# A change to a kernel

A Trainium2 kernel in raw Bass. Each change is traced through the code before it is run; then its result is given, and at the end why.

## The inputs

The reference program's inputs, by name, type and shape:

~~~text
x: float32 [8, 256, 256]
ctx_1024: float32 [8, 256, 256]
mask_1x1xSxS2_ik0: int32 [1, 1, 256, 256]
L0_attn_Wq: float32 [256, 256]
L0_attn_bq: float32 [256]
L0_attn_Wk: float32 [256, 256]
L0_attn_bk: float32 [256]
L0_attn_Wv: float32 [256, 256]
L0_attn_bv: float32 [256]
L0_attn_Wo: float32 [256, 256]
L0_attn_bo: float32 [256]
L0_xattn_Wv: float32 [256, 256]
L0_xattn_bv: float32 [256]
L0_xattn_Wk: float32 [256, 256]
L0_xattn_bk: float32 [256]
L0_xattn_Wq: float32 [256, 256]
L0_xattn_bq: float32 [256]
L0_xattn_Wo: float32 [256, 256]
L0_xattn_bo: float32 [256]
L0_ffn_Wg: float32 [256, 8]
L0_ffn_W1: float32 [8, 256, 1024]
L0_ffn_b1: float32 [8, 1024]
L0_ffn_W2: float32 [8, 1024, 256]
L0_ffn_b2: float32 [8, 256]
~~~

## The kernel

This version passes the check below. Parts that the changes do not touch are left out, as marked.

~~~python
from contextlib import ExitStack
from functools import partial
import concourse.bass as bass
from concourse import mybir
F32 = mybir.dt.float32
F32R = mybir.dt.float32r
BF16 = mybir.dt.bfloat16
I32 = mybir.dt.int32
U32 = mybir.dt.uint32
ALU = mybir.AluOpType
ACT = mybir.ActivationFunctionType
AX = mybir.AxisListType
P = 128
NB = 8
S = 256
# ... lines 16 to 40 left out
class Step:
# ... lines 42 to 48 left out
    def inside(self, count):
        return not isinstance(self.v, int) or 0 <= self.v < count
LAST_BATCH = Step((NB - 1) // 2, (NB - 1) % 2)
def pipeline(eng, count, lag, body, first):
    for n in range(first):
        body(Step(n // 2, n % 2))
    pairs = (count - first) // 2
# ... lines 56 to 58 left out
    for n in range(first + 2 * pairs, count + lag):
        body(Step(n // 2, n % 2))
def wait_count(eng, sem, count, apart):
    if apart is not None and not isinstance(count, int):
        register, passed = apart
        eng.reg_mov(register, count)
        count = eng.snap(register)
        eng.wait_ge(passed, 16)
    eng.wait_ge(sem, count)
# ... lines 68 to 72 left out
    def wait(self, eng, step, k=None, apart=None):
# ... lines 74 to 82 left out
    def wait(self, eng, step, apart=None):
# ... lines 84 to 96 left out
def sem(core, name):
    return core.ctx.enter_context(core.nc.semaphore(name))
def event(core, name, per=1):
    return Event(sem(core, name), per)
def dma_event(core, name, per=1):
    return ParityDma([sem(core, f"{name}{i}") for i in range(2)], per)
def run(core):
    nc, t = core.nc, core.t
    core.psum = [core.ctx.enter_context(nc.psum_tensor(f"bank{i}", [P, 512], F32)) for i in range(8)]
    top = nc.sbuf_usable_end
    core.base = (nc.sbuf_base + 63) // 64 * 64
    core.cursor = core.base
    core.top = top
# ... lines 110 to 119 left out
    for name, (engine, setup, finish) in programs.items():
        @engine
        def _(eng, name=name, setup=setup, finish=finish):
# ... lines 123 to 129 left out
def buffer(core, name, free, dt=F32, parts=P):
# ... lines 131 to 149 left out
    core.cursor = place(NE - 3)
    plan_even_stacks(core)
    assert core.cursor <= place(NE - EARLY)
    core.cursor = places
    plan_odd_stacks(core)
    assert core.cursor <= place(NE - 3)
    core.cursor = zone
    plan_late_experts(core, late_end)
    assert core.cursor <= places
    core.cursor = places
    core.experts_w = buffer(core, "experts_w", [NE * PLACE])
def plan_shared(core):
    sb = partial(buffer, core)
    core.ident = sb("ident", [P])
    core.ones = sb("ones", [P])
    core.x2 = sb("x2", [TT, D])
    core.logits = sb("logits", [TT, NE])
    core.gate_w = sb("gate_w", [KT, NE])
    core.top8 = sb("top8", [TT, 8])
    core.idx8 = sb("idx8", [TT, 8], U32)
    core.tile_expert = sb("tile_expert", [MAX_TILES + 1], I32)
    core.tile_loads = sb("tile_loads", [MAX_TILES + 1], I32)
    core.tile_col = sb("tile_col", [MAX_TILES + 1], I32)
    core.stats = sb("stats", [3, KT, 6])
    core.moments = sb("moments", [3, KT, 2])
    core.rstd = sb("rstd", [3, KT])
    core.minus_half = sb("minus_half", [KT])
    core.neg_ksq = sb("neg_ksq", [KT])
    core.r_den = sb("r_den", [KT])
    core.bias_col = {k: sb("bias_" + "_".join(k), [KT])
# ... lines 180 to 182 left out
    core.w = {}
    core.tr_hi, core.tr_lo = [None] * 3, [None] * 3
    core.tr_hi[2], core.tr_lo[2] = sb("tr_hi2", [KT, S], F32R), sb("tr_lo2", [KT, S], F32R)
    core.w["xattn", "Wo"] = (sb("xattnWoh", [KT, D], F32R), sb("xattnWol", [KT, D], F32R))
    core.xn_ffn = sb("xn_ffn", [KT, D])
    core.xf_t = sb("xf_t", [KT, S])
def plan_early(core):
    sb = partial(buffer, core)
    core.neg_half = sb("neg_half", [P])
    for i in range(2):
        core.tr_hi[i], core.tr_lo[i] = sb(f"tr_hi{i}", [KT, S], F32R), sb(f"tr_lo{i}", [KT, S], F32R)
    for n in ("q", "p"):
        core.hi[n], core.lo[n] = sb(n + "_hi", [KT, S], F32R), sb(n + "_lo", [KT, S], F32R)
# ... lines 196 to 199 left out
    core.bias_row = {k: sb("bias_" + "_".join(k), [D])
# ... lines 201 to 203 left out
    core.q_stack, core.k_stack, core.v_aug = ([sb(f"{n}0", shape, dt), None] for n, shape, dt in (
        ("q_stack", [KT, H // KT, S], F32R), ("k_stack", [H // KT, S], F32R), ("v_aug", [KT, H, 32], F32)))
    core.hi["k"], core.lo["k"] = sb("k_hi", [KT, S], F32R), sb("k_lo", [KT, S], F32R)
def plan_odd_stacks(core):
    sb = partial(buffer, core)
    core.q_stack[1] = sb("q_stack1", [KT, H // KT, S], F32R)
    core.k_stack[1] = sb("k_stack1", [H // KT, S], F32R)
    core.v_aug[1] = sb("v_aug1", [KT, H, 32])
    core.exp_ring = sb("exp_ring", [8, 2, S])
    core.heads_t = sb("heads_t", [4, S])
    core.heads = sb("heads", [KT, D])
    core.value_bias = core.heads[:, 0, :].rearrange("p (m n) -> p m n", m=KT)
    core.ident_bf = sb("ident_bf", [P], BF16)
    core.mask_q = sb("mask_q", [KT, S], BF16)
    core.mask_k = sb("mask_k", [KT, S], BF16)
    core.max_hi = sb("max_hi", [S], F32R)
    core.max_lo = sb("max_lo", [S], F32R)
    core.one_rows = core.max_hi[0:1, :]
    core.row_max = sb("row_max", [KT, H])
    core.r_heads = sb("r_heads", [KT, H])
    for n in ("cq", "ck"):
        core.hi[n], core.lo[n] = sb(n + "_hi", [KT, S], F32R), sb(n + "_lo", [KT, S], F32R)
    core.ctx_in = sb("ctx_in", [KT, D])
    core.xn = sb("xn", [KT, D])
    core.xn_cross = sb("xn_cross", [KT, D])
    core.x1 = sb("x1", [KT, D])
    core.full = sb("full", [KT, S])
    core.mask_int = core.full[:, :, :].bitcast(I32)
    core.q_sq, core.k_sq = sb("q_sq", [KT, S]), sb("k_sq", [KT, S])
    core.prob = sb("prob", [KT, S])
def plan_late_experts(core, late_end):
    sb = partial(buffer, core)
    core.hid_t = [sb(f"hid_t{i}", [FT, P]) for i in range(2)]
    core.y = [sb(f"y{i}", [D]) for i in range(2)]
    start = core.cursor
    row_hot, tile_vals = sb("row_hot", [count(1), P], F32R), sb("tile_vals", [count(1), 3, *col_shape(1)], F32R)
    end, core.cursor = core.cursor, start
    core.filler = sb("filler", [2, NE // 2, P])
    assert core.cursor <= end
    core.cursor = start + KT * S * 4
    assert core.cursor == late_end
    core.b1_rows = sb("b1_rows", [P])
    core.cursor = end
    core.b1_cols = sb("b1_cols", [NE * FT])
    core.b2_row = sb("b2_row", [NE * D])
    core.slots_in = [sb(f"slots_in{i}", [D]) for i in range(2)]
    core.slots_t = [sb(f"slots_t{i}", [KT, P]) for i in range(2)]
    core.b1_tile = [sb(f"b1_tile{i}", [FT]) for i in range(2)]
    core.gather_now = [sb(f"gather_now{i}", [1], U32) for i in range(2)]
    core.scatter_now = [sb(f"scatter_now{i}", [1], U32) for i in range(2)]
    core.iota_f = sb("iota_f", [P])
    core.iota_p = sb("iota_p", [TT], I32)
    core.token_f = sb("token_f", [TT])
    core.strict = sb("strict", [P])
    core.choice = sb("choice", [TT, 2])
    core.onehot = sb("onehot", [2, TT, NE])
    core.both = sb("both", [TT, NE])
    start = core.cursor
    core.totals = sb("totals", [TT, NE])
    core.within = sb("within", [TT, NE])
    core.running = [sb(f"running{i}", [TT, NE]) for i in range(2)]
    end, core.cursor = core.cursor, start
    core.cmp_tiles = sb("cmp_tiles", [LAST, NE - 1])
    core.jumps = sb("jumps", [LAST, NE - 1])
    assert core.cursor <= end
    core.cursor = start
    core.tmp = sb("tmp", [3, COLS[1] + 1])
    assert core.cursor <= end
    core.cursor = start
    core.iota_i = sb("iota_i", [P], I32)
    core.cursor = end
    core.rank = sb("rank", [TT, NE])
    core.picked = sb("picked", [2, TT, NE])
    core.slot = sb("slot", [2, TT])
    core.slot_int, core.tile_int, core.row_int = (sb(n, [2, TT], I32) for n in ("slot_int", "tile_int", "row_int"))
    core.slot_tile = sb("slot_tile", [2, TT])
    core.slot_row = sb("slot_row", [2, TT])
    core.first_count = sb("first_count", [NE])
    core.cmp_count = sb("cmp_count", [NE, 16])
    core.own_tiles = sb("own_tiles", [NE])
    core.tiles_of = [sb(f"tiles_of{i}", [NE]) for i in range(2)]
    core.taken_to = sb("taken_to", [NE])
    core.taken = sb("taken", [NE])
    core.jump = sb("jump", [NE])
    core.expert_f = sb("expert_f", [LAST])
    core.loads_f = sb("loads_f", [LAST])
    core.col_f = sb("col_f", [LAST])
    core.delta = sb("delta", [TT])
# ... lines 292 to 295 left out
    core.local_hot = [sb(f"local_hot{g}", [count(g), LOCAL[g]]) for g in range(2)]
    core.local_vals = [sb(f"local_vals{g}", [3, count(g), LOCAL[g]]) for g in range(2)]
# ... lines 298 to 308 left out
    core.row_hot = ([sb(f"row_hot{i}", [count(0), P], F32R) for i in range(2)], [row_hot])
    core.tile_vals = ([sb(f"tile_vals{i}", [count(0), 3, *col_shape(0)], F32R) for i in range(2)], [tile_vals])
    assert core.cursor <= end
    core.cursor = end
def count(g):
# ... lines 314 to 355 left out
def setup_sync(core, e):
# ... lines 357 to 360 left out
    for i, (m, n) in enumerate(WEIGHTS):
        loads(core, e, raw_weight(core, i), t[f"L0_{m}_{n}"].rearrange("(k p) n -> p k n", p=P),
                   E[("weights", "weights_value", "weights_cross", "weights_last")[i // 2]])
def setup_constants(core, e):
# ... lines 365 to 367 left out
    for (m, n), dst in core.bias_row.items():
        row = t[f"L0_{m}_{n}"].rearrange("(a n) -> a n", a=1)
        loads(core, e, dst[:, :], row.partition_broadcast(P), sem)
    loads(core, e, core.gate_w[:, :, :], t["L0_ffn_Wg"].rearrange("(k p) n -> p k n", p=P), sem)
def bias_columns(core, e, key, sem):
    (m, n), dst = key, core.bias_col[key]
    with core.nc.allow_non_contiguous_dma("256 bias values, one per partition"):
        for k in range(KT):
            if m == "xattn":
                col = core.t[f"L0_{m}_{n}"].rearrange("(i c d o) -> c d i o", c=KT, d=HD, o=1)[k]
            else:
                col = core.t[f"L0_{m}_{n}"][k * P:(k + 1) * P].rearrange("(p o) -> p o", o=1)
# ... lines 380 to 393 left out
def setup_scalar(core, e):
# ... lines 395 to 400 left out
    e.activation(core.mask_k[:, :, :], core.psum[7][:, :], ACT.Copy).then_inc(E["masks_ready"], 1)
def setup_gpsimd(core, e):
# ... lines 403 to 411 left out
    e.tensor_copy(core.ident_bf[:, :], core.ident[:, :]).then_inc(pool, 1)
# ... lines 413 to 429 left out
                        .to_broadcast([1, H // KT, S])).then_inc(E["prior_pool"], 16)
    for p in range(2):
        e.memset(core.q_stack[p][:, :, :, :].bitcast(F32), 0.0).then_inc(E["stacks_zero"], 1)
def setup_vector(core, e):
    E = core.E
    e.wait_ge(E["mask_in"], 16)
    e.tensor_scalar(core.mask_q[:, :, :], core.mask_int, 0.0, MASKED, ALU.is_equal, ALU.mult)\
        .then_inc(E["neg_mask"], 1)
def setup_tensor(core, e):
    E = core.E
    e.wait_ge(E["const_pool"], 11)
    e.wait_ge(E["neg_mask"], 1)
    for kt in range(KT):
        for qt in range(KT):
            mm = e.matmul(core.psum[7][:, kt * S + qt * P:kt * S + (qt + 1) * P],
                          core.mask_q[:, qt, kt * P:(kt + 1) * P], core.ident_bf[:, :], start=True, stop=True)
    mm.then_inc(E["neg_mask"], 1)
def split_weights(core, name, e, first, count, loads_sem, loads_count):
    E, pieces = core.E, weight_pieces(core)
    if name == "scalar":
        e.wait_ge(E[loads_sem], loads_count)
    for i in range(first, first + count):
        raw, hi, lo = pieces[i]
        if name == "scalar":
            e.activation(hi, raw, ACT.Copy).then_inc(E["weights_split"], 1)
        elif name == "vector":
            e.wait_ge(E["weights_split"], i + 1)
            e.tensor_tensor(lo, raw, hi.bitcast(F32), ALU.subtract).then_inc(E["const_vec"], 1)
    if name == "tensor" and first == 0:
        e.wait_ge(E["const_vec"], count)
def setup_over(core, e):
    E = core.E
    e.wait_ge(E["prior_pool"], 64)
    e.wait_ge(E["value_ones"], 2)
    e.wait_ge(E["consts_in"], 16 * 10)
def combine_values(core, name, e, part):
    E = core.E
    raw_v, raw_o = (raw_weight(core, WEIGHTS.index(("attn", n))) for n in ("Wv", "Wo"))
    value_t = core.heads_t[:, 0:KT, :]
    hi, lo = core.w["attn", "Wvo"]
    if name == "tensor":
        if part == 0:
            e.wait_ge(E["weights_value"], 32)
            e.wait_ge(E["masks_ready"], 1)
            for m in range(KT):
                for k in range(KT):
                    mm = e.transpose(core.psum[7][:, m * D + k * P:m * D + (k + 1) * P],
                                     raw_v[:, k, m * P:(m + 1) * P], core.ident[:, :])
            mm.then_inc(E["value_t"], 1)
        elif part == 1:
            e.wait_ge(E["value_t_copied"], 1)
            for k in range(KT):
                for m in range(KT):
                    mm = e.matmul(core.psum[3][:, k * D:(k + 1) * D], value_t[:, m, k * P:(k + 1) * P],
                                  raw_o[:, m, :], start=m == 0, stop=m == KT - 1)
            mm.then_inc(E["value_product"], 1)
        else:
            e.wait_ge(E["value_bias"], KT)
            for m in range(KT):
                mm = e.matmul(core.psum[4][:, 0:D], core.value_bias[:, m, :], raw_o[:, m, :],
                              start=m == 0, stop=m == KT - 1)
            mm.then_inc(E["bias_product"], 1)
            e.wait_ge(E["value_lo"], 1)
    elif name == "scalar":
        if part == 0:
            e.wait_ge(E["value_t"], 1)
            e.activation(value_t, core.psum[7][:, :], ACT.Copy).then_inc(E["value_t_copied"], 1)
        elif part == 1:
            e.wait_ge(E["value_product"], 1)
            e.activation(hi[:, :, :], core.psum[3][:, :], ACT.Copy).then_inc(E["value_hi"], 1)
    elif name == "vector":
        if part == 1:
            e.wait_ge(E["value_hi"], 1)
            e.tensor_tensor(lo[:, :, :], core.psum[3][:, :], hi[:, :, :].bitcast(F32), ALU.subtract)\
                .then_inc(E["value_lo"], 1)
            e.wait_ge(E["consts_in"], 16 * 10)
            for m in range(KT):
                e.tensor_scalar(core.value_bias[:, m, :], core.ones[:, :], core.bias_col["attn", "bv"][:, m:m + 1],
                                None, ALU.mult).then_inc(E["value_bias"], 1)
        elif part == 2:
# ... lines 510 to 518 stand in the diff
    if name != "gpsimd":
        at(-1, st_normalise, 0)
    split_weights(core, name, eng, 0, 2, "weights", 16 * 2)
    at(-1, st_transpose, "xnT")
    combine_values(core, name, eng, 0)
    split_weights(core, name, eng, 2, 4, "weights_cross", 16 * 2)
    if name == "scalar":
        eng.wait_ge(core.E["consts_first"], 16 * 4)
    at(-1, st_project, "k")
    at(-1, st_project, "q")
    combine_values(core, name, eng, 1)
    at(-1, st_key_norms)
# ... lines 531 to 536 stand in the diff
def attention(core, name, eng, it):
    def at(lag, fn, *args):
        b = it.back(lag)
        if b.inside(NB):
            fn(core, name, eng, b, it, *args)
    def scores(lag, *tiles):
        for n in tiles:
            at(lag, st_scores, n)
    def exps(lag, *tiles):
        for n in tiles:
            at(lag, st_exps, n)
    if name == "sync":
        if it.v == 1:
            for x in range(EARLY):
                load_expert(core, eng, x, core.E["experts_in"])
        if it.v >= 0:
            at(0, st_project, "ck")
            at(0, st_project, "cq")
        at(-1, st_normalise, 0)
        if it.v == -1:
            setup_constants(core, eng)
            core.e["p_q"].wait(eng, it.back(-1))
            rows = core.t["x"].rearrange("b (t p) d -> p (b t) d", p=P)
            loads(core, eng, core.x2[:, 2 * KT:, :], rows[:, 2 * KT:, :], core.E["x_rest"])
        at(3, st_output)
        at(3, st_normalise, 2)
        at(1, st_maxima)
        if it.v == NB:
            experts_sync(core, eng)
        elif it.v == NB + 1:
            experts_rest_sync(core, eng)
        return
    choosing, placing = it.v == NB, it.v == NB + 1
    if it.v == -1:
        first_iteration(core, name, eng, it)
        return
    if it.v > 0:
        at(0, st_rbf)
    elif name in ("tensor", "scalar"):
        setup_over(core, eng)
    at(-1, st_moments, 0)
    scores(1, 3)
    at(3, st_output)
    exps(2, 0, 1)
    at(0, st_rbf_split)
    at(3, st_moments, 2)
    if choosing and name == "gpsimd":
        routing_gpsimd(core, eng)
    if choosing and name == "vector":
        memory_over(core, eng)
        routing_choice(core, eng, 0)
    if placing and name == "vector":
# ... lines 589 to 594 stand in the diff
        table_product(core, eng, 0, 0)
    at(2, st_weighted, 0)
    exps(2, 7)
    at(0, st_moments, 1)
    exps(2, 8, 9)
    at(0, st_normalise, 1)
    exps(2, 10)
    if choosing and name == "tensor":
        prefix_product(core, eng, 0)
    if placing and name == "tensor":
# ... lines 605 to 610 stand in the diff
    at(2, st_weighted, 1)
    exps(2, 12)
    if placing and name == "tensor":
        table_product(core, eng, 0, 2)
    at(-1, st_normalise, 0)
    exps(2, 13, 14, 15)
    at(3, st_normalise, 2)
    if choosing and name == "scalar":
        routing_exp(core, eng, 0)
    if choosing and name == "vector":
        routing_counts(core, eng, 0)
        first_tiles(core, eng)
    if placing and name == "tensor":
        table_product(core, eng, 0, 3)
        b1_transpose(core, eng)
    if placing and name == "vector":
        routing_table(core, eng, 0, 2)
# ... lines 628 to 635 stand in the diff
    at(-1, st_project, "k")
    scores(1, 10, 11)
    at(-1, st_project, "q")
    at(-1, st_value)
    at(-1, st_key_norms)
    at(2, st_weighted, 3)
    scores(1, 12, 13)
    at(3, st_router_transpose)
# ... lines 644 to 649 stand in the diff
    scores(0, 0, 1, 2)
    if choosing and name == "vector":
        routing_slots(core, eng, 0)
        routing_table(core, eng, 0, 0)
def bank_free(eng, b, *readers):
    for event, back, k in readers:
        if b.back(back).inside(NB):
            event.wait(eng, b.back(back), k)
            return
def st_moments(core, name, eng, b, it, n):
    stats, eps_done, rstd_done, done = (core.e[f"ln{n}{x}"] for x in ("_stats", "_eps", "_rstd", ""))
    if name == "vector":
        src = core.x1[:, :, :] if n == 1 else x2_of(core, b)
        if n == 0:
            if isinstance(b.v, int) and b.v < 2:
                eng.wait_ge(core.E[f"x_first{b.v}"], 16)
            else:
                eng.wait_ge(core.E["x_rest"], 16)
        elif n == 1:
            core.e["x1"].wait(eng, b, apart=core.apart)
        else:
            core.e["x2"].wait(eng, b, apart=core.apart)
        for t in range(KT):
            stats.at(eng.bn_stats(core.stats[:, n, t, :], src[:, t, :]))
        for t in range(KT):
            stats.wait(eng, b, t, apart=core.apart)
            stats.at(eng.bn_aggr(core.moments[:, n, t, :], core.stats[:, n, t, :]))
    elif name == "gpsimd":
        stats.wait(eng, b, apart=core.apart)
        eps_done.at(eng.tensor_scalar(core.rstd[:, n, :], core.moments[:, n, :, 1], EPS, None, ALU.add))
        eps_done.wait(eng, b)
        rstd_done.at(eng.tensor_tensor(core.rstd[:, n, :], core.rstd[:, n, :], core.minus_half[:, :], ALU.pow))
def st_normalise(core, name, eng, b, it, n):
    rstd_done, done = core.e[f"ln{n}_rstd"], core.e[f"ln{n}"]
    if name == "vector":
        src = core.x1[:, :, :] if n == 1 else x2_of(core, b)
        dst = (core.xn, core.xn_cross, core.xn_ffn)[n]
        rstd_done.wait(eng, b)
        if n == 0:
            core.e["p_xnT"].wait(eng, b.back(1))
        elif n == 1:
            core.e["p_xcT"].wait(eng, b.back(1))
        else:
            core.e["p_xfT"].wait(eng, b.back(1))
            core.xn_stored.wait(eng, b.back(1))
        for t in range(KT):
            done.at(eng.tensor_scalar(dst[:, t, :], src[:, t, :], core.moments[:, n, t, 0:1],
                                      core.rstd[:, n, t:t + 1], ALU.subtract, ALU.mult))
    elif name == "gpsimd" and n == 0:
        bias = core.bias_row["attn", "bo"][:, :].rearrange("p (o n) -> p o n", o=1).to_broadcast([P, KT, D])
        done.wait(eng, b)
        if isinstance(b.v, int) and b.v == 0:
            eng.wait_ge(core.E["output_bias"], 1)
        core.e["xb"].at(eng.tensor_tensor(x2_of(core, b), x2_of(core, b), bias, ALU.add))
    elif name == "sync" and n == 0:
        core.e["p_ctxT"].wait(eng, b.back(1), apart=core.apart)
        rows = core.t["ctx_1024"].rearrange("b (t p) d -> b p t d", p=P)
        core.ctx_loaded.at(eng.dma_start(core.ctx_in[:, :, :], rows[b.v]), b)
    elif name == "sync" and n == 2:
        store_normalised(core, eng, b)
def store_normalised(core, eng, b):
    core.e["ln2"].wait(eng, b, apart=core.apart)
    rows = core.xn_dram.rearrange("(b t p) d -> b p t d", p=P, t=KT)
    core.xn_stored.at(eng.dma_start(rows[b.v], core.xn_ffn[:, :, :]), b)
def st_transpose(core, name, eng, b, it, which):
    src, bank, res = {
        "xnT": (core.xn, 2, 0), "hT": (core.heads, 2, 2),
        "ctxT": (core.ctx_in, 2, 1), "xcT": (core.xn_cross, 1, 0),
    }[which]
    done, hi, lo = (core.e[x] for x in (f"p_{which}", f"{which}_hi", f"{which}_lo"))
    ps = core.psum[bank]
    if name == "tensor":
        if which == "xnT":
            bank_free(eng, b, (core.e["ctxT_lo"], 1, 0))
        elif which == "hT":
            bank_free(eng, b, (core.e["gate"], 1, 0), (core.e["v_split"], -3, 0))
        elif which == "ctxT":
            bank_free(eng, b, (core.e["hT_lo"], 3, 0), (core.e["v_split"], 0, 0))
        elif which == "xcT":
            core.e["x1"].wait(eng, b, 0)
# ... lines 730 to 761 left out
def split_product(eng, out, left, right, skip=False, start=True, stop=True):
    terms = [(lh, rh) for (lh, _), (rh, _) in zip(left, right)]
    terms += [(lh, rl) for (lh, _), (_, rl) in zip(left, right)]
    terms += [(ll, rh) for (_, ll), (rh, _) in zip(left, right)]
# ... lines 766 to 769 left out
def st_project(core, name, eng, b, it, which):
# ... lines 771 to 778 left out
    ps = core.psum[bank]
# ... lines 780 to 842 left out
def st_value(core, name, eng, b, it):
    ps = core.psum[2]
# ... lines 845 to 862 left out
def st_key_norms(core, name, eng, b, it):
    ps = core.psum[1]
# ... lines 865 to 876 left out
def st_rbf(core, name, eng, b, it):
    ps = core.psum[0]
# ... lines 879 to 909 left out
def st_rbf_out(core, name, eng, b, it):
    banks = (core.psum[1], core.psum[0])
# ... lines 912 to 937 left out
def st_cross_value(core, name, eng, b, it):
    ps = core.psum[1]
# ... lines 940 to 957 left out
def st_scores(core, name, eng, b, it, n):
    q_stack, k_stack = core.q_stack[b.p], core.k_stack[b.p]
    i, c = n // 2, n % 2
    ps = core.psum[3 + n % 4]
    if name == "tensor":
# ... lines 963 to 971 left out
        eng.matmul(ps[:, :], core.ident_bf[:, :], core.mask_q[:, :, :], start=True, stop=False,
# ... lines 973 to 984 left out
def st_maxima(core, name, eng, b, it):
    ps = core.psum[0]
# ... lines 987 to 1009 left out
def st_exps(core, name, eng, b, it, n):
    rows = QROWS + 2
    i, c = n // 2, n % 2
    ps = core.psum[3 + n % 4]
    if name == "tensor":
# ... lines 1015 to 1022 left out
        eng.matmul(ps[:, :], core.ident_bf[:, :], core.mask_k[:, :, :], start=True, stop=False,
# ... lines 1024 to 1037 left out
def st_weighted(core, name, eng, b, it, g):
    ps = core.psum[7]
# ... lines 1040 to 1059 left out
def st_heads_transposed(core, name, eng, b, it):
    for qt in range(KT):
        ps = core.psum[qt]
# ... lines 1063 to 1086 left out
def st_output(core, name, eng, b, it):
    ps = core.psum[1]
# ... lines 1089 to 1109 left out
def st_router_transpose(core, name, eng, b, it):
    ps = core.psum[2]
# ... lines 1112 to 1123 left out
def st_router(core, name, eng, b, it):
    ps = core.psum[2]
# ... lines 1126 to 1181 left out
def prefix_banks(core, g):
    ps = core.psum[(0, 7)[g]]
# ... lines 1184 to 1193 left out
def table_product(core, e, g, c):
# ... lines 1195 to 1198 left out
    for tt in range(count(g)):
        mm = e.matmul(core.psum[(0, 7)[g]][:, 0:3 * COLS[g]], core.row_hot[g][buf][:, tt, :],
                      core.tile_vals[g][buf][:, tt, :, :, :].rearrange("p a e t -> p (a e t)"),
                      start=c == 0 and tt == 0, stop=c == 3 and tt == count(g) - 1)
    mm.then_inc(r["table"], 1)
def b1_transpose(core, e):
    r, n = core.r, NE * FT
    e.wait_ge(r["b1_in"], 16 * NE)
    e.transpose(core.psum[0][:, 2 * P:2 * P + n], core.b1_rows[0:n, :], core.ident[0:n, 0:n]).then_inc(r["b1_t"], 1)
# ... lines 1208 to 1293 left out
def filler_product(core, e, half):
    e.wait_ge(core.r["counted"], 2)
    e.wait_ge(core.r["filler"], half + 1)
    for x in range(NE // 2):
        col = 3 * P + half * NE // 2 + x
        for tt in range(2):
            mm = e.matmul(core.psum[7][:, col:col + 1], core.filler[:, tt, x, :], core.token_f[:, tt:tt + 1],
                          start=tt == 0, stop=tt == 1)
    mm.then_inc(core.r["filled"], 1)
def filler_columns(core, e):
    e.wait_ge(core.r["filled"], 2)
    link(core, e.tensor_copy(core.first_ids[:, :], core.psum[7][:, 3 * P:3 * P + NE]))
# ... lines 1306 to 1379 left out
def routing_table(core, e, g, c):
    r, j, n, width = core.r, c // 2, count(g), LOCAL[g]
# ... lines 1382 to 1404 left out
def routing_index(core, e, g):
# ... lines 1406 to 1410 left out
    ps = core.psum[(0, 7)[g]][:, 0:3 * COLS[g]].rearrange("p (a c) -> p a c", a=3)
    link(core, e.tensor_copy(core.table[g][:, :, 0:COLS[g]], ps))
    if g == 0:
        link(core, e.tensor_copy(core.b1_cols[:, :], core.psum[0][:, 2 * P:2 * P + NE * FT]))
# ... lines 1415 to 1539 left out
def ex_rows_t(core, name, eng, b):
    ps = core.psum[0]
# ... lines 1542 to 1559 left out
def ex_hidden(core, name, eng, b):
    half_tiles = FT // 2
    banks = [core.psum[3 + 2 * b.p + half] for half in range(2)]
# ... lines 1563 to 1591 left out
def ex_out(core, name, eng, b):
    ps = core.psum[1 + b.p]
# ... lines 1594 to 1628 left out
INPUTS = ["x", "ctx_1024", "mask_1x1xSxS2_ik0"] + [
    f"L0_{m}_{n}" for m in ("attn", "xattn") for n in ("Wq", "bq", "Wk", "bk", "Wv", "bv", "Wo", "bo")] + [
# ... lines 1631 to 1643 left out
~~~

## The check

Each version is built for the chip and then run in the instruction-level simulator with its race detector on. The run must end, and the outputs must be finite and agree with the reference within bounds. A version can fail by a data race, a semaphore race, a deadlock, NaN or inf, wrong values, a read of memory that it has not written, or a refusal by the build. The simulator fills memory that was never written with NaN and refuses most reads of bytes that still belong to an earlier tile.

## Change 1, to the kernel above

~~~diff
--- before.py
+++ after.py
@@ -510,9 +510,14 @@
             e.wait_ge(E["bias_product"], 1)
             row = core.bias_row["attn", "bo"]
             e.tensor_tensor(row[:, :], core.psum[4][:, 0:D], row[:, :], ALU.add).then_inc(E["output_bias"], 1)
+def keep_going(core, name, eng, count):
+    if name == "tensor":
+        for _ in range(count):
+            eng.matmul(core.psum[6][:, :], core.ident_bf[:, :], core.mask_q[:, :, :], start=True, stop=True)
 def first_iteration(core, name, eng, it):
     def at(lag, fn, *args):
         fn(core, name, eng, it.back(lag), it, *args)
+    keep_going(core, name, eng, 7)
     at(-1, st_moments, 0)
     if name == "gpsimd":
         setup_stacks(core, eng)
@@ -531,6 +536,7 @@
     at(-1, st_rbf)
     combine_values(core, name, eng, 2)
     at(-1, st_value)
+    keep_going(core, name, eng, 4)
     split_weights(core, name, eng, 6, 2, "weights_last", 16 * 2)
     if name == "gpsimd":
         at(-1, st_normalise, 0)
@@ -589,6 +595,8 @@
         routing_table(core, eng, 0, 1)
     at(0, st_transpose, "ctxT")
     exps(2, 2, 3, 4)
+    if it.v == 0:
+        keep_going(core, name, eng, 5)
     at(0, st_rbf_out)
     exps(2, 5, 6)
     if placing and name == "tensor":
@@ -605,6 +613,8 @@
         table_product(core, eng, 0, 1)
     if it.v == 0 and name == "tensor":
         eng.wait_ge(core.E["const_vec"], len(weight_pieces(core)))
+    if it.v == 0:
+        keep_going(core, name, eng, 2)
     at(0, st_project, "ck")
     exps(2, 11)
     at(0, st_transpose, "xcT")
@@ -628,8 +638,12 @@
         routing_table(core, eng, 0, 3)
         routing_index(core, eng, 0)
     scores(1, 4, 5)
+    if it.v == 0:
+        keep_going(core, name, eng, 4)
     at(0, st_project, "cq")
     at(-1, st_transpose, "xnT")
+    if it.v == 0:
+        keep_going(core, name, eng, 4)
     scores(1, 6)
     at(2, st_weighted, 2)
     scores(1, 7, 8, 9)
@@ -644,6 +658,8 @@
     at(2, st_heads_transposed)
     scores(1, 14, 15)
     at(3, st_router)
+    if it.v == 0:
+        keep_going(core, name, eng, 3)
     at(0, st_cross_value)
     at(1, st_maxima)
     at(2, st_transpose, "hT")
~~~

### Trace

1. The hunks in order.
 - Hunk 1 adds `keep_going`: on the tensor queue only, `count` matmuls write `core.psum[6][:, :]` from `core.ident_bf` (stationary) and `core.mask_q` (moving), with `start=True, stop=True` and no increment. It also adds a call with 7 at the head of `first_iteration`.
 - Hunk 2 adds 4 after `st_value` in `first_iteration`.
 - Hunk 3 adds 5 before `st_rbf_out` when `it.v == 0`.
 - Hunk 4 adds 2 before `st_project "ck"`, same condition.
 - Hunk 5 adds 4 before `st_project "cq"` and 4 after `st_transpose "xnT"`, same condition.
 - Hunk 6 adds 3 before `st_cross_value`, same condition.
 - No buffer, semaphore, wait or increment is added or removed. The total is 7+4+5+2+4+4+3 = 29 matmuls.

2. Operand legality. `ident_bf` is `sb("ident_bf", [P], BF16)`, so 128 × 128 bf16. `mask_q` is `[KT, S]` bf16 with S = 256. `core.value_bias` splits one `[D]` row by `m=KT`, and `setup_tensor` indexes bank columns as `kt * S + qt * P` with P = 128, so KT = 2 and the moving operand has 512 columns. The output is `[P, 512]` fp32, 2 KiB, exactly one bank. The Trainium skill's PSUM page limits one matmul output to one bank of 512 fp32, so this fits. Both inputs have the same dtype and both span 128 partitions. `st_scores` issues `eng.matmul(ps[:, :], core.ident_bf[:, :], core.mask_q[:, :, :], start=True, stop=False,` with these same shapes. Legal by size, memory and dtype.

3. Who writes the inputs before the first of the 7? `mask_q` is written by `setup_vector`: `e.tensor_scalar(core.mask_q[:, :, :], core.mask_int, ...)` with `.then_inc(E["neg_mask"], 1)`. `ident_bf` is written by `setup_gpsimd` with `.then_inc(pool, 1)`. `setup_tensor` has `e.wait_ge(E["const_pool"], 11)` and `e.wait_ge(E["neg_mask"], 1)`, then reads both. The lines that run the setup of each program (123 to 129) are left out, but the tuple is `(engine, setup, finish)`. `combine_values` part 0 also waits for `masks_ready`, which descends from `setup_tensor`'s product. With the setup at the head of the tensor queue, the 7 matmuls stand behind both waits. `pool` is bound in left-out lines; `setup_tensor` already depends on that count for the same bytes.

4. Could `neg_mask` reach 1 by the tensor engine's own increment? The tensor's `mm.then_inc(E["neg_mask"], 1)` comes after its own wait of 1, so only the vector write can meet that wait. No added line touches this semaphore. Closed by the order inside `setup_tensor`.

5. Are the inputs overwritten while a filler matmul reads them? The fillers signal nothing, so a later writer would have to be ordered by something else. `mask_q` and `ident_bf` sit in `plan_odd_stacks`, whose bytes are later given to `experts_w`. `st_scores` reads both for every batch, from iteration 0 to iteration 8 (`scores(1, ...)` with batch 7). The last filler is issued in iteration 0. The PSUM page says matmuls start and complete in program order, so any writer ordered after the last scores product is ordered after all fillers. The one expert load that starts at `it.v == 1` is `for x in range(EARLY)`, and its place is not shown, yet it must spare bytes that scores still read through iteration 8. Closed by those later reads.

6. Who else uses bank 6? The printed banks are: transposes 2 and 1; `st_value` 2; key norms 1; `st_rbf` 0; `st_rbf_out` 1 and 0; cross value 1; maxima 0; weighted 7; heads transposed `psum[qt]`, 0 and 1; output 1; router 2; `combine_values` 7, 3, 4; setup 7; `prefix_banks` and `table_product` 0 or 7; `filler_product` 7; `b1_transpose` 0; `ex_rows_t` 0; `ex_out` `psum[1 + b.p]`, 1 and 2. Only `psum[3 + n % 4]` in scores and exps, and `ex_hidden` with `3 + 2 * b.p + half`, reach 6. `st_project` takes its bank from left-out lines 771 to 778; this is the one printed gap. It runs in steady iterations between scores and exps that rotate over 3 to 6, and nothing printed places it in bank 6.

7. First iteration by hand. At `it.v == -1`, `attention` calls `first_iteration` and returns. The printed calls there include moments, transpose, projections, `combine_values` parts 0 to 2, rbf and value. `combine_values` uses banks 7, 3 and 4: `psum[3]` is read by scalar and vector, `psum[4]` by vector. The fillers write 6, a different bank, so those readers meet no collision. `setup_scalar` reads `psum[7]` into `mask_k`, perhaps while the 7 fillers run; again another bank. Some first-iteration lines (531 to 536) show partly in the hunk context; they hold `st_rbf`, part 2 and `st_value`.

8. Iteration 0 by hand. `scores(1, ...)` gives batch -1 and `exps(2, ...)` batch -2; `inside(NB)` is false for both, since `0 <= self.v` fails. So nothing of the ring runs until `scores(0, 0, 1, 2)` at the end, with banks 3, 4 and 5. The last filler (3, before `st_cross_value`) is issued before that. Bank 6 is first used by tile 3 in iteration 1: `scores(1, 3)` for batch 0, `3 + 3 % 4 = 6`.

9. Does that first product take a stale sum? Its first matmul has `start=True`, so it clears the bits over the bank and overwrites. The stale mask values stand only until then. A reader of tile 3 must wait on an increment from the scores product, which is issued after all fillers and, by the program-order rule, completes after them. No reader can overlap a filler in bank 6. In a middle trip and the last, `it.v == 0` is false, so no filler exists beside live tiles 3, 7, 11 or 15.

10. Is `it.v` an int at 0? `st_moments` takes `isinstance(b.v, int) and b.v < 2` for `x_first0` and `x_first1`, and at lag -1 batch 1 is iteration 0. The existing `if it.v == 0 and name == "tensor"` guards the `const_vec` wait as well.

11. Do fillers break an open accumulation group? A `start=True` clears the bits of bank 6 alone on its quadrants. Any groups open around the calls are in other banks. Tensor neighbours: before `st_project "ck"` the filler follows the `const_vec` wait; before `st_cross_value` it follows `st_router` in bank 2. No tensor instruction between depends on count or position.

12. Waiting. The fillers carry no wait and no increment, so they add no edge between engines and cannot close a cycle. No event count moves, so `p_*` and `E` thresholds keep their values. The values written are products of the identity and finite `MASKED` or 0, so no NaN arises.

13. Weighing. No fault was found. The riskiest access is the unsignalled write of bank 6 in iteration 0, ahead of batch 0's tile 3; `scores(1, 3)`, with its `start=True` product behind the fillers on the same queue, closes it. The remaining doubt is the left-out bank of `st_project`: were it 6, a collision with its readers would follow, but no printed line suggests it. The forecast is a pass.

Verdict before the run: it passes the check (chance of passing: 93 in 100).

### Result

The version passed the check. It also gave the right result on a Trainium2 chip.

## Why change 1 passed

A near version failed with a data race:

~~~text
PsumBankConflict: PSUM bank conflict (core 0): DVE READ(bank6) and the earlier PE WRITE(bank6) both use PSUM bank 6, partitions 0-31, and nothing orders them: the earlier instruction is PE instruction #236 and engine DVE is only synchronized with PE instructions through #227.
Prior Instruction I-2957 :  PE Matmult out=[dt.float32@bank6_set:[[512, 128], [1, 512]]] in=[dt.bfloat16@mask_q_114_set:[[512, 128], [1, 512]], dt.bfloat16@ident_bf_113_set:[[128, 128], [1, 128]]] start_tensor_calc=True stop_tensor_calc=True tile_size=(128, 128) tile_position=(0, 0) 
[cut]
~~~

From that version to this one:

~~~diff
--- before.py
+++ after.py
@@ -596,5 +596,5 @@
     at(0, st_transpose, "ctxT")
     exps(2, 2, 3, 4)
-    if it.v in (0, 1):
+    if it.v == 0:
         keep_going(core, name, eng, 5)
     at(0, st_rbf_out)
@@ -614,5 +614,5 @@
     if it.v == 0 and name == "tensor":
         eng.wait_ge(core.E["const_vec"], len(weight_pieces(core)))
-    if it.v in (0, 1):
+    if it.v == 0:
         keep_going(core, name, eng, 2)
     at(0, st_project, "ck")
~~~

The place most likely to break is bank 6, which the fillers write with no wait and no increment. The rule, from the PSUM page and the message, is that two engines must not touch one bank and quadrant unordered.

Bank 6 belongs to tiles with `n % 4 == 3`, through `core.psum[3 + n % 4]`. `if it.v == 0:` keeps the later fillers out of their lifetime. In iteration 0, `scores(1, ...)` and `exps(2, ...)` ask for batches -1 and -2, which `inside` refuses. `scores(0, 0, 1, 2)` uses banks 3, 4 and 5. Tile 3 first comes at `scores(1, 3)` in iteration 1, behind every filler on the tensor queue.

The near version wrote `if it.v in (0, 1):` twice. In iteration 1 its fillers follow `scores(1, 3)`, whose bank the vector engine still reads. The message's Matmult writes all 512 columns of bank 6 from `mask_q` and `ident_bf` with start and stop both True. The printed mask product of scores has `stop=False`, so this is a filler. Vector was synchronized through #227, the filler is #236, and no increment ties them. That #227 is tile 3's product, and which of the two calls #236 came from, are likely but not named.

The trace in hindsight. The forecast was right. Step 8 decided it, with step 9: no tile lives in bank 6 until iteration 1, behind all 29 fillers.

Step 11 is false: "it follows `st_router` in bank 2". At iteration 0 `at(3, st_router)` is batch -3, which `inside` refuses, so no router product is issued there. The finding survives.

Steps 3, 6 and 9 rested on left-out lines: the setup order, the bank of `st_project`, and the wait of tile 3's reader. Step 5's placing of the early experts is an inference. The simulator pass settles that the detector saw no conflict from `st_project` in this schedule; its bank remains unprinted.

To carry over. When unsignalled dummy matmuls are added to a PSUM bank, find the first iteration in which a live tile owns that bank, and check that every dummy is issued before that tile's first product on the tensor queue.
